# A change to a kernel

A Trainium2 kernel in raw Bass. Each change is traced through the code before it is run; then its result is given, and at the end why.

## The inputs

From the reference program:

~~~python
kernel_name = 'mk_decoder_postln_d1_seqx_r4_260e45'
~~~

The reference program's inputs, by name, type and shape:

~~~text
x: float32 [4, 512, 512]
ctx_1024: float32 [4, 512, 256]
L0_attn_w_qkv: float32 [512, 1536]
L0_attn_w_o: float32 [512, 512]
L0_xattn_Wq: float32 [128, 256]
L0_xattn_bq: float32 [128]
L0_xattn_Wk: float32 [128, 256]
L0_xattn_bk: float32 [128]
L0_ffn_w_gate: float32 [2048, 512]
L0_ffn_w_up: float32 [2048, 512]
L0_ffn_w_down: float32 [512, 2048]
~~~

## The kernel

This version passes the check below. Parts that the changes do not touch are left out, as marked.

~~~python
from contextlib import ExitStack
import numpy as np
import concourse.bass as bass
from concourse import mybir
F32 = mybir.dt.float32
F32R = mybir.dt.float32r
BF16 = mybir.dt.bfloat16
ALU = mybir.AluOpType
ACT = mybir.ActivationFunctionType
AX_X = mybir.AxisListType.X
P = 128
B, T, D = 4, 512, 512
# ... lines 13 to 16 left out
TT = T // P
KD = D // P
KC = C // P
FF = 2048
FT = FF // P
NS = FF // 512
LN_EPS = 1e-5
Q_EPS = 1e-5
QB = 128.0
ROUND = float(3 << 22)
# ... lines 27 to 29 left out
NTILES = B * T // P
# ... lines 31 to 48 left out
class Order:
    def __init__(self, names):
        self.names = list(names)
        self.place = {n: i + 1 for i, n in enumerate(self.names)}
        assert len(self.place) == len(self.names)
        self.n = len(self.names)
    def after(self, name, turn=0, primed=0):
        return turn * self.n + (self.place[name] + primed)
def wait_apart(eng, semaphore, value, passed):
    eng.wait_ge(semaphore, value)
    eng.sem_inc(passed, 1)
def prepare_weights(nc, io, const, w, scratch):
    with ExitStack() as ctx:
        def sb(name, shape, dt):
            return ctx.enter_context(nc.sbuf_tensor(name, shape, dt))
        def sem(name):
            return ctx.enter_context(nc.semaphore(name))
# ... lines 66 to 80 left out
        chain = sem("weights_chain")
# ... lines 82 to 133 left out
        def _(dve):
            links = [0]
            def link(ins):
                links[0] += 1
                ins.then_inc(chain, 1)
                dve.wait_ge(chain, links[0])
# ... lines 140 to 150 left out
            def make_ternary(k, buf):
# ... lines 152 to 154 left out
                if k == 2:
                    for r in range(KD):
                        cols = slice(r * FF, (r + 1) * FF)
# ... lines 158 to 173 left out
            for k, (name, buf, load) in enumerate(ffn):
# ... lines 175 to 177 left out
                dve.tensor_reduce(abs_sum[:, k:k + 1], raw[buf][:], AX_X, ALU.add,
                                  apply_absolute_value=True).then_inc(summed, 1)
# ... lines 180 to 182 left out
        def _(pe):
            a, b = CONST["ident"]
            ident = const["f32"][:, a:b]
# ... lines 186 to 192 left out
            for k, (name, _, _) in enumerate(ffn):
# ... lines 194 to 196 left out
                for n in range(NB):
# ... lines 198 to 200 left out
                    for j in range(8):
                        if name == "down":
                            jb, r = 2 * n + j // 4, j % 4
# ... lines 204 to 253 left out
    before = None
# ... lines 255 to 286 left out
def attention(nc, io, const, w, scratch):
# ... lines 288 to 293 left out
    with ExitStack() as ctx:
        def sb(name, shape, dt):
            return ctx.enter_context(nc.sbuf_tensor(name, shape, dt))
        def sem(name):
            return ctx.enter_context(nc.semaphore(name))
# ... lines 299 to 310 left out
        out_sb = sb("out_sb", [P, 2, D], F32)
# ... lines 312 to 315 left out
        stats = sb("stats", [P, TT, 6], F32)
        moments = sb("moments", [P, TT, 2], F32)
        rstd = sb("rstd", [P, TT], F32)
# ... lines 319 to 337 left out
        var_ready = sem("var_ready")
        power_ready = sem("power_ready")
        eps_added = sem("eps_added")
        rstd_ready = sem("rstd_ready")
# ... lines 342 to 344 left out
        passed = sem("waits_passed")
        chain = sem("attention_chain")
# ... lines 347 to 358 left out
        def _(sp):
            def load_stacks(b, g):
                for i in range(2):
# ... lines 362 to 364 left out
                    wait_emptied(sp, b, ("proj", g, i))
                    for j in range(HG):
                        rows = slice(DH * j, DH * (j + 1))
                        for place, half in enumerate(((0, 0, 1), (0, 1, 0))[i]):
                            sp.dma_start(stack[DH * place:DH * (place + 1), g % 2, i, j, :].bitcast(F32),
                                         stage[rows, i, half, :].bitcast(F32)).then_inc(stacks_loaded[g % 2], 16)
            def load_shift(b, g):
                wait_emptied(sp, b, ("mt", g))
                for half in range(2):
                    for j in range(HG):
                        sp.dma_start(stack[96 + half:97 + half, g % 2, 0, j, :].bitcast(F32),
                                     shift[j:j + 1, half, :].bitcast(F32)).then_inc(shift_loaded, 16)
            with sp.Fori(0, B) as b:
                sp.dma_start(ctx_sb[:], io["ctx"][bass.ds(b, 1), :, :].rearrange("o (t p) c -> p (o t) c", p=P)).then_inc(ctx_loaded, 16)
                sp.dma_start(x_sb[:], io["x"][bass.ds(b, 1), :, :].rearrange("o (t p) d -> p (o t) d", p=P)).then_inc(x_loaded, 16)
                for name, _ in items:
# ... lines 381 to 384 left out
                    if name[0] == "xm":
                        t = name[1]
                        wait_apart(sp, x2_ready, tiles.after(t, b), passed)
                        sp.dma_start(scratch["x2"][bass.ds(b * TT + t, 1), :, :].rearrange("o p d -> (o p) d"),
                                     out_sb[:, t % 2, :]).then_inc(x2_stored[t % 2], 16)
            for k in range(2):
                sp.wait_ge(x2_stored[k], 16 + 16 * B * TT // 2)
        @block.gpsimd
        def _(pool):
# ... lines 394 to 396 left out
            with pool.Fori(0, B) as b:
                for n in range(2 * TT):
                    t = n % TT
                    pool.wait_ge(var_ready, b * (2 * TT) + (n + 1))
                    pool.tensor_tensor(rstd[:, t:t + 1], moments[:, t, 1:2], eps[:], ALU.add).then_inc(eps_added, 1)
                    pool.wait_ge(eps_added, b * (2 * TT) + (n + 1))
                    pool.tensor_tensor(rstd[:, t:t + 1], rstd[:, t:t + 1], power[:], ALU.pow).then_inc(rstd_ready, 1)
        @block.scalar
        def _(act):
            with act.Fori(0, B) as b:
                for name, bank in items:
# ... lines 408 to 411 left out
                    if kind == "ctxT":
                        act.copy(ctxT[0][:, name[1], :], src[:, :]).then_inc(hi_ready, 1)
# ... lines 414 to 416 left out
                    if kind == "xT":
                        act.copy(xT[0][:, name[1], :], src[:, :]).then_inc(hi_ready, 1)
                    if kind == "proj":
                        g, i = name[1:]
                        act.copy(stage[:, i, 0, :], src[:, :]).then_inc(hi_ready, 1)
                    if kind == "mt":
                        act.copy(shift[:, 0, :], src[0:HG, :]).then_inc(hi_ready, 1)
                    if kind == "aT":
                        act.copy(aT[0][:, name[1], :], src[:, :]).then_inc(hi_ready, 1)
                    if kind == "x1T":
                        t = name[1]
                        act.copy(xT[0][:, :, t * P:(t + 1) * P],
                                 src[:, :].rearrange("p (c l) -> p c l", c=KD)).then_inc(hi_ready, 1)
                    if kind == "av_end":
                        act.wait_ge(o_ready, b * NG + (name[1] + 2))
                        act.copy(oT[:, 0, name[1], :], o_f32[:]).then_inc(hi_ready, 1)
                    if kind == "v":
                        t = name[1]
                        wait_full(act, b, name)
                        act.copy(v_sb[:, t, :], src[:, :]).then_inc(emptied[bank], 1)
                    if kind == "energy":
                        t = name[1]
                        act.wait_ge(x_max_ready, energies.after(name, b))
# ... lines 440 to 450 left out
        def _(dve):
# ... lines 452 to 454 left out
            for k in range(6):
                dve.sem_inc(emptied[k], 1)
            dve.sem_inc(o_ready, 1)
            for k in range(2):
                dve.sem_inc(x2_stored[k], 16)
            with dve.Fori(0, B) as b:
                links = [0]
                def link(ins):
                    links[0] += 1
                    ins.then_inc(chain, 1)
                    dve.wait_ge(chain, b * CHAIN + links[0])
                def lower(out, src, name):
                    dve.wait_ge(hi_ready, halves.after(name, b))
                    return dve.tensor_tensor(out[0], src, out[1], ALU.subtract)
                norms = [0]
                def layer_norm(t, out, value):
                    links[0] += 1
                    dve.bn_stats(stats[:, t, :], value).then_inc(chain, 1)
                    wait_apart(dve, chain, b * CHAIN + links[0], passed)
                    dve.bn_aggr(moments[:, t, :], stats[:, t, :]).then_inc(var_ready, 1)
                    norms[0] += 1
                    dve.wait_ge(rstd_ready, b * (2 * TT) + norms[0])
                    return dve.tensor_scalar(out, value, moments[:, t, 0:1], rstd[:, t:t + 1], ALU.subtract, ALU.mult)
                for name, bank in items:
# ... lines 479 to 484 left out
                    if kind == "xproj":
                        i = name[1]
                        dve.wait_ge(hi_ready, halves.after(name, b))
# ... lines 488 to 506 left out
                    if kind == "energy":
                        t = name[1]
                        wait_full(dve, b, name)
                        dve.tensor_reduce(x_neg_max[:, t:t + 1], src[:, :], AX_X, ALU.max, negate=True).then_inc(x_max_ready, 1)
# ... lines 511 to 513 left out
                        dve.tensor_scalar(e, e, x_inv[:, t:t + 1], None, ALU.mult).then_inc(x_norm_ready, 1)
                    if kind == "ms":
# ... lines 516 to 521 left out
                        dve.tensor_reduce(out, value, AX_X, ALU.max, negate=True).then_inc(emptied[bank], 1)
                    if kind == "av_end":
# ... lines 524 to 526 left out
                        dve.tensor_tensor(o_f32[:], ps[OB][:, :], den_inv[:], ALU.mult).then_inc(o_ready, 1)
                        lower((oT[:, 1, g, :], oT[:, 0, g, :]), o_f32[:], name).then_inc(o_lo_ready, 1)
                    if kind == "wo":
                        t = name[1]
                        wait_full(dve, b, name)
                        dve.tensor_tensor(x_sb[:, t, :], src[:, :], x_sb[:, t, :], ALU.add).then_inc(emptied[bank], 1)
                        wait_emptied(dve, b, name)
                        layer_norm(t, x_sb[:, t, :], x_sb[:, t, :]).then_inc(x1_ready, 1)
                    if kind == "xm":
# ... lines 536 to 538 left out
                        dve.tensor_tensor(out_sb[:, t % 2, :], src[:, :], x_sb[:, t, :], ALU.add).then_inc(emptied[bank], 1)
                        wait_emptied(dve, b, name)
                        layer_norm(t, out_sb[:, t % 2, :], out_sb[:, t % 2, :]).then_inc(x2_ready, 1)
                assert links[0] == CHAIN
        @block.tensor
        def _(pe):
            a, b_ = CONST["ident"]
            ident = const["f32"][:, a:b_]
            ident_b = const["ident_b"][:]
            pe.wait_ge(stack_ones, 2)
            with pe.Fori(0, B) as b:
# ... lines 550 to 553 left out
                def halves_of(pair, *index):
                    return [h[index] for h in pair]
                for name, bank in items:
                    kind = name[0]
                    out = ps[bank] if bank is not None else None
                    if bank is not None and kind not in ("av_end", "wo"):
                        pe.wait_ge(emptied[bank], banks[bank].after(name, b))
                    ins = None
                    if kind == "ctxT":
# ... lines 563 to 565 left out
                        for t in range(TT):
                            ins = pe.transpose(out[:, t * P:(t + 1) * P], ctx_sb[:, t, c * P:(c + 1) * P], ident)
                    if kind == "xproj":
                        i = name[1]
                        wait_emptied(pe, b, ("ctxT", KC - 2), ("ctxT", KC - 1))
                        for c in range(KC):
                            cols = slice((i * KC + c) * P, (i * KC + c + 1) * P)
                            ins = three_terms(out[:, :], [w["x_hi"][:, cols], w["x_lo"][:, cols]],
# ... lines 574 to 578 left out
                    if kind == "aT":
                        n = name[1]
                        pe.wait_ge(x_norm_ready, energies.after(("energy", TT - 1), b))
                        for t in range(TT):
                            ins = pe.transpose(out[:, t * P:(t + 1) * P], e_sb[:, t // 2, t % 2, n * P:(n + 1) * P], ident)
                    if kind == "xT":
# ... lines 585 to 587 left out
                        for t in range(TT):
                            ins = pe.transpose(out[:, t * P:(t + 1) * P], x_sb[:, t, c * P:(c + 1) * P], ident)
                    if kind == "proj":
                        g, i = name[1:]
                        cols = slice(i * D + g * P, i * D + (g + 1) * P)
                        wait_emptied(pe, b, ("xT", KD - 2), ("xT", KD - 1))
                        for c in range(KD):
                            ins = three_terms(out[:, :], [w["qkv_hi"][:, c, cols], w["qkv_lo"][:, c, cols]],
                                              [h[:, c, :] for h in xT], c == 0, c == KD - 1)
                    if kind == "v":
                        t = name[1]
                        wait_emptied(pe, b, ("xT", KD - 2), ("xT", KD - 1))
                        for c in range(KD):
                            ins = three_terms(out[:, :], [h[:, c, t * P:(t + 1) * P] for h in xT],
                                              [w["qkv_hi"][:, c, 2 * D:], w["qkv_lo"][:, c, 2 * D:]], c == 0, c == KD - 1)
                    if kind == "ms":
# ... lines 604 to 607 left out
                        for t in ((0, 1), (2,), (3,))[a]:
# ... lines 609 to 612 left out
                            ins = pe.matmul(out[:, lo:lo + m], ident_b, const["mask_s"][:, 0:m], start=False, stop=True)
                    if kind == "mt":
                        g = name[1]
                        wait_emptied(pe, b, ("ms", g, HG - 1, 1), ("ms", g, HG - 1, 2))
                        for t in range(TT):
                            ins = pe.transpose(out[0:HG, t * P:(t + 1) * P], neg_max[:, t, :], ident)
                    if kind == "st":
# ... lines 620 to 623 left out
                        for kt in ((0,), (1,), (2, 3))[a]:
# ... lines 625 to 628 left out
                            ins = pe.matmul(out[:, at:at + m], ident_b, const["mask_st"][:, 256 - m:256], start=False, stop=True)
                    if kind == "av":
# ... lines 631 to 637 left out
                        rows = slice(DH * j, DH * (j + 1))
# ... lines 639 to 646 left out
                    if kind in ("wo_a", "wo"):
                        t = name[1]
                        bk = bank_of[("wo", t)]
                        if kind == "wo_a":
                            pe.wait_ge(emptied[bk], banks[bk].after(("wo", t), b))
# ... lines 652 to 661 left out
                    if kind == "x1T":
                        t = name[1]
                        pe.wait_ge(x1_ready, tiles.after(t, b))
                        for c in range(KD):
                            ins = pe.transpose(out[:, c * P:(c + 1) * P], x_sb[:, t, c * P:(c + 1) * P], ident)
                    if kind == "xm":
                        t = name[1]
                        wait_emptied(pe, b, ("x1T", t))
                        for c in range(TT):
                            ins = three_terms(out[:, :], [h[:, c, t * P:(t + 1) * P] for h in xT],
                                              [h[:, c, :] for h in aT], c == 0, c == TT - 1)
                    if ins is not None:
                        ins.then_inc(full[bank], 1)
def feed_forward(nc, io, const, w, scratch):
    with ExitStack() as ctx:
        def sb(name, shape, dt):
            return ctx.enter_context(nc.sbuf_tensor(name, shape, dt))
        def sem(name):
            return ctx.enter_context(nc.semaphore(name))
        gate_w = sb("gate_w", [P, KD, FF], BF16)
        up_w = sb("up_w", [P, KD, FF], BF16)
        down_w = sb("down_w", [P, FT, D], BF16)
        x2 = sb("x2", [P, NTILES, D], F32)
        x2q_f = sb("x2q_f", [P, D], F32)
        x2q = sb("x2q", [P, D], BF16)
        x2qT = sb("x2qT", [P, KD, P], BF16)
        gated = sb("gated", [P, 2, 512], F32)
        inner = sb("inner", [P, 2, 512], F32)
# ... lines 690 to 696 stand in the diff
        row = sb("row", [P, 4, 8], F32)
        row2 = sb("row2", [P, 4, 8], F32)
        r_sb = sb("r_sb", [P, D], F32)
        out_sb = sb("ff_out", [P, 2, D], F32)
        stats = sb("ff_stats", [P, 6], F32)
        moments = sb("ff_moments", [P, 2], F32)
        rstd = sb("ff_rstd", [P, 1], F32)
        power = sb("ff_power", [P, 1], F32)
        eps = sb("ff_eps", [P, 1], F32)
        gu_ps = [ctx.enter_context(nc.psum_tensor(f"gu_ps{k}", [P, 2, 512], F32)) for k in range(2)]
        t1_ps = ctx.enter_context(nc.psum_tensor("t1_ps", [P, 512], F32))
        h1_ps = ctx.enter_context(nc.psum_tensor("h1_ps", [P, 512], F32))
        t2_ps = ctx.enter_context(nc.psum_tensor("t2_ps", [P, 512], F32))
        h2_ps = ctx.enter_context(nc.psum_tensor("h2_ps", [P, 512], F32))
# ... lines 711 to 719 stand in the diff
        t1_full, t1_free = sem("t1_full"), sem("t1_free")
        h1_full, h1_free = sem("h1_full"), sem("h1_free")
        t2_full, t2_free = sem("t2_full"), sem("t2_free")
        h2_full, h2_free = sem("h2_full"), sem("h2_free")
        y2qT_full, y2qT_free = sem("y2qT_full"), sem("y2qT_free")
        down_full, down_free = sem("down_full"), sem("down_free")
        y2_max = sem("y2_max")
        y2q_ready = sem("y2q_ready")
        var_ready = sem("ff_var_ready")
        eps_added = sem("ff_eps_added")
        power_ready = sem("ff_power_ready")
        rstd_ready = sem("ff_rstd_ready")
        out_ready = sem("out_ready")
# ... lines 733 to 770 stand in the diff
                    wait_apart(sp, out_ready, i + (t + 1), passed)
                    sp.dma_start(out_rows[bass.ds(i + t, 1), :, :].rearrange("o p d -> (o p) d"),
                                 out_sb[:, t, :]).then_inc(out_stored[t], 16)
            for t in range(2):
                sp.wait_ge(out_stored[t], 16 + 16 * NTILES // 2)
        @block.gpsimd
        def _(pool):
            pool.memset(eps[:], LN_EPS).then_inc(power_ready, 1)
            pool.memset(power[:], -0.5).then_inc(power_ready, 1)
            pool.wait_ge(power_ready, 2)
            with pool.Fori(0, NTILES) as i:
                pool.wait_ge(var_ready, i + 1)
                pool.tensor_tensor(rstd[:], moments[:, 1:2], eps[:], ALU.add).then_inc(eps_added, 1)
                pool.wait_ge(eps_added, i + 1)
# ... lines 785 to 847 stand in the diff
            def quantise_x2(i, k, first):
                c = lambda n: row[:, k, n:n + 1]
                x = x2[:, bass.ds(i, 1), :].rearrange("p o d -> p (o d)")
                at = i * N_QX
                step = [0]
                def link(ins):
                    step[0] += 1
                    ins.then_inc(x_chain, 1)
                    dve.wait_ge(x_chain, at + step[0])
                link(dve.tensor_reduce(c(0), x, AX_X, ALU.max, apply_absolute_value=True))
                link(dve.tensor_scalar(c(0), c(0), Q_EPS, None, ALU.max))
                link(dve.reciprocal(c(1), c(0)))
                link(dve.tensor_scalar(c(1), c(1), QB, None, ALU.mult))
# ... lines 861 to 945 stand in the diff
            passes(dve, body)
        @block.tensor
        def _(pe):
            a, b = CONST["ident"]
            ident = const["f32"][:, a:b]
            ident_b = const["ident_b"][:]
            a, b = CONST["h128"]
# ... lines 953 to 1057 stand in the diff
        def sb(name, shape, dt):
            return ctx.enter_context(nc.sbuf_tensor(name, shape, dt))
        const = {"f32": sb("const_f32", [P, NCONST], F32), "ident_b": sb("ident_b", [P, P], BF16),
                 "mask_s": sb("mask_s", [P, 256], BF16), "mask_st": sb("mask_st", [P, 256], BF16),
                 "ones32": sb("ones32", [P, DH], F32)}
        w = {"inv": sb("w_inv", [P, 4], F32), "scale": sb("w_scale", [P, 4], F32), "bias": sb("bias", [P, 2], F32)}
        scratch = {"gate": nc.dram_tensor("gate_ternary", (P, KD * FF), BF16).ap(),
                   "up": nc.dram_tensor("up_ternary", (P, KD * FF), BF16).ap(),
                   "down": nc.dram_tensor("down_ternary", (P, FT * D), BF16).ap(),
                   "x2": nc.dram_tensor("x2_rows", (NTILES, P, D), F32).ap()}
        with ExitStack() as inner:
            for name, shape in (("qkv", [P, KD, 3 * D]), ("o", [P, KD, D]), ("x", [P, 2 * C])):
                for half in ("hi", "lo"):
                    w[f"{name}_{half}"] = inner.enter_context(nc.sbuf_tensor(f"w_{name}_{half}", shape, F32R))
            prepare_weights(nc, io, const, w, scratch)
            attention(nc, io, const, w, scratch)
        feed_forward(nc, io, const, w, scratch)
_INS = ["x", "ctx_1024", "L0_attn_w_qkv", "L0_attn_w_o", "L0_xattn_Wq", "L0_xattn_bq", "L0_xattn_Wk", "L0_xattn_bk",
        "L0_ffn_w_gate", "L0_ffn_w_up", "L0_ffn_w_down"]
_SHORT = ["x", "ctx", "w_qkv", "w_o", "Wq", "bq", "Wk", "bk", "gate", "up", "down"]
def kernel(**inputs):
    import numpy as _np
    import concourse.bacc as _bacc
    from concourse import mybir as _mybir
    from concourse.bass_utils import run_bass_kernel_spmd as _run
    nc = _bacc.Bacc("TRN2", target_bir_lowering=False, num_devices=1)
    arrays, io = {}, {}
    for name, short in zip(_INS, _SHORT):
        a = _np.ascontiguousarray(inputs[name])
# ... lines 1087 to 1094 left out
~~~

## The check

Each version is built for the chip and then run in the instruction-level simulator with its race detector on. The run must end, and the outputs must be finite and agree with the reference within bounds. A version can fail by a data race, a semaphore race, a deadlock, NaN or inf, wrong values, a read of memory that it has not written, or a refusal by the build. The simulator fills memory that was never written with NaN and refuses most reads of bytes that still belong to an earlier tile.

## Change 1, to the kernel above

~~~diff
--- before.py
+++ after.py
@@ -690,7 +690,7 @@
         innerT = sb("innerT", [P, 2, 512], F32)
         y1 = sb("y1", [P, 2, FF], F32)
         y1T = sb("y1T", [P, 2, 512], F32)
-        y2 = sb("y2", [P, FF], F32)
+        y2 = sb("y2", [P, 2, FF], F32)
         y2q = sb("y2q", [P, FF], BF16)
         y2qT = sb("y2qT", [P, FF], BF16)
         amax = sb("amax", [P, 2, 8], F32)
@@ -711,9 +711,10 @@
         x2qT_ps = t1_ps[:, 0:256].bitcast(BF16)
         y2qT_ps = t2_ps[:, :].bitcast(BF16)
         down_ps = h2_ps
-        ffn_loaded = sem("ffn_loaded")
+        ffn_loaded = [sem(f"ffn_loaded{k}") for k in range(2)]
         x2_loaded = [sem(f"x2_loaded{k}") for k in range(2)]
         x2q_ready = sem("x2q_ready")
+        xT_full, xT_free = sem("xT_full"), sem("xT_free")
         gu_full = sem("gu_full")
         gate_read = sem("gate_read")
         inner_ready = sem("inner_ready")
@@ -733,38 +734,33 @@
         out_stored = [sem(f"out_stored{k}") for k in range(2)]
         factor_kept = sem("factor_kept")
         passed = sem("ff_waits_passed")
-        chain = sem("ff_chain")
         x_chain = sem("x_chain")
+        y_chain = sem("y_chain")
+        s_chain = sem("s_chain")
         N_QX = 7
-        N_BACK = 9
-        t1_order = Order(["x2qT"] + [("t1", n) for n in range(NS)])
-        h1_order = Order([("h1", n) for n in range(NS)])
-        gu_order = Order(range(NS))
+        N_QY = 8
         out_rows = io["out"].rearrange("b (t p) d -> (b t) p d", p=P)
+        LAG = 3
         def passes(eng, body):
-            body(0, 0, True, False, False)
-            body(1, 1, True, True, False)
+            def lone(i):
+                body(i, i % 2, *[0 <= i - lag < NTILES for lag in (-1, 0, 1, 2, 3)])
+            for i in range(LAG):
+                lone(i)
             with eng.Fori(1, NTILES // 2 - 1) as pair:
-                body(pair * 2, 0, True, True, True)
-                body(pair * 2 + 1, 1, True, True, True)
-            body(NTILES - 2, 0, True, True, True)
-            body(NTILES - 1, 1, True, True, True)
-            body(NTILES, 0, False, True, True)
-            body(NTILES + 1, 1, False, False, True)
-        def of_tile(order, name, tile, primed=0):
-            return tile * order.n + (order.place[name] + primed)
-        def of_mid(n, i, primed=0):
-            return i * NS + (n + 1 - NS + primed)
-        def of_back(n, i, per):
-            return i * per + (n + 1 - 2 * per)
+                body(pair * 2 + 1, 1, True, True, True, True, True)
+                body(pair * 2 + 2, 0, True, True, True, True, True)
+            for i in range(NTILES - 1, NTILES + LAG):
+                lone(i)
+        def after(per, tile, n=0):
+            return tile * per + (n + 1)
         block = ctx.enter_context(nc.Block())
         @block.sync
         def _(sp):
             sp.dma_start(x2[:, 0:1, :], scratch["x2"][0:1].rearrange("n p d -> p n d")).then_inc(x2_loaded[0], 16)
-            sp.dma_start(gate_w[:].rearrange("p c n -> p (c n)"), scratch["gate"]).then_inc(ffn_loaded, 16)
-            sp.dma_start(up_w[:].rearrange("p c n -> p (c n)"), scratch["up"]).then_inc(ffn_loaded, 16)
-            sp.dma_start(down_w[:].rearrange("p c n -> p (c n)"), scratch["down"]).then_inc(ffn_loaded, 16)
+            sp.dma_start(gate_w[:].rearrange("p c n -> p (c n)"), scratch["gate"]).then_inc(ffn_loaded[0], 16)
+            sp.dma_start(up_w[:].rearrange("p c n -> p (c n)"), scratch["up"]).then_inc(ffn_loaded[0], 16)
             sp.dma_start(x2[:, 1:, :], scratch["x2"][1:].rearrange("n p d -> p n d")).then_inc(x2_loaded[1], 16)
+            sp.dma_start(down_w[:].rearrange("p c n -> p (c n)"), scratch["down"]).then_inc(ffn_loaded[1], 16)
             with sp.Fori(0, NTILES // 2) as pair:
                 i = pair * 2
                 for t in range(2):
@@ -785,63 +781,71 @@
                 pool.tensor_tensor(rstd[:], rstd[:], power[:], ALU.pow).then_inc(rstd_ready, 1)
         @block.scalar
         def _(act):
-            def body(i, k, front, mid, back):
-                def copy_t1(n):
-                    act.wait_ge(t1_full, of_tile(t1_order, ("t1", n), i))
-                    act.copy(innerT[:, n % 2, :], t1_ps[:, :]).then_inc(t1_free, 1)
-                def copy_t2(n):
-                    act.wait_ge(t2_full, of_mid(n, i))
-                    act.copy(y1T[:, n % 2, :], t2_ps[:, :]).then_inc(t2_free, 1)
-                def copy_h2(n):
-                    act.wait_ge(h2_full, of_mid(n, i))
-                    if n == 0 and back:
-                        act.wait_ge(y2q_ready, i - 1)
-                    act.copy(y2[:, n * 512:(n + 1) * 512], h2_ps[:, :]).then_inc(h2_free, 1)
+            def copy_x2qT(tile):
+                act.wait_ge(xT_full, after(1, tile))
+                act.copy(x2qT[:].rearrange("p c n -> p (c n)"), x2qT_ps).then_inc(xT_free, 1)
+            def copy_t1(tile, n):
+                act.wait_ge(t1_full, after(NS, tile, n))
+                act.copy(innerT[:, n % 2, :], t1_ps[:, :]).then_inc(t1_free, 1)
+            def copy_t2(tile, n):
+                act.wait_ge(t2_full, after(NS, tile, n))
+                act.copy(y1T[:, n % 2, :], t2_ps[:, :]).then_inc(t2_free, 1)
+            def copy_y2qT(tile, n):
+                act.wait_ge(y2qT_full, after(2, tile, n))
+                act.copy(y2qT[:, n * 1024:(n + 1) * 1024], y2qT_ps).then_inc(y2qT_free, 1)
+            def body(i, k, has_next, has_0, has_1, has_2, has_3):
+                o = 1 - k
+                def copy_h2(tile, half, n, older):
+                    act.wait_ge(h2_full, after(NS, tile, n))
+                    if n == 0 and older:
+                        act.wait_ge(y2q_ready, after(1, tile - 2))
+                    act.copy(y2[:, half, n * 512:(n + 1) * 512], h2_ps[:, :]).then_inc(h2_free, 1)
                 def silu(n):
-                    act.wait_ge(gu_full, of_tile(gu_order, n, i))
+                    act.wait_ge(gu_full, after(NS, i, n))
                     act.wait_ge(inner_ready, i * NS + (n + 1))
                     act.activation(gated[:, n % 2, :], gu_ps[n % 2][:, 0, :], ACT.Silu,
                                    scale=row[:, k, 3:4]).then_inc(gate_read, 1)
-                if front:
-                    act.wait_ge(t1_full, of_tile(t1_order, "x2qT", i))
-                    act.copy(x2qT[:].rearrange("p c n -> p (c n)"), x2qT_ps).then_inc(t1_free, 1)
+                if has_0:
                     silu(0)
-                if mid:
-                    copy_t2(0)
-                if back:
-                    for n in range(2):
-                        act.wait_ge(y2qT_full, of_back(n, i, 2))
-                        act.copy(y2qT[:, n * 1024:(n + 1) * 1024], y2qT_ps).then_inc(y2qT_free, 1)
-                if front:
+                if has_3:
+                    copy_y2qT(i - 3, 1)
+                if has_1:
+                    copy_t1(i - 1, 3)
+                if has_2:
+                    copy_t2(i - 2, 2)
+                if has_0:
                     silu(1)
-                if mid:
-                    copy_h2(0)
-                    copy_t2(1)
-                if front:
-                    copy_t1(0)
+                if has_2:
+                    copy_h2(i - 2, k, 2, False)
+                    copy_t2(i - 2, 3)
+                if has_0:
+                    copy_t1(i, 0)
+                if has_2:
+                    copy_h2(i - 2, k, 3, False)
+                if has_0:
                     silu(2)
-                if mid:
-                    copy_h2(1)
-                    copy_t2(2)
-                if front:
-                    copy_t1(1)
+                if has_1:
+                    copy_t2(i - 1, 0)
+                if has_0:
+                    copy_t1(i, 1)
+                if has_1:
+                    copy_h2(i - 1, o, 0, has_3)
+                if has_0:
                     silu(3)
-                if mid:
-                    copy_h2(2)
-                    copy_t2(3)
-                if front:
-                    copy_t1(2)
-                if mid:
-                    copy_h2(3)
-                if front:
-                    copy_t1(3)
+                if has_next:
+                    copy_x2qT(i + 1)
+                if has_1:
+                    copy_t2(i - 1, 1)
+                if has_0:
+                    copy_t1(i, 2)
+                if has_1:
+                    copy_h2(i - 1, o, 1, False)
+                if has_2:
+                    copy_y2qT(i - 2, 0)
+            copy_x2qT(0)
             passes(act, body)
         @block.vector
         def _(dve):
-            dve.sem_inc(t1_free, 1)
-            dve.sem_inc(h1_free, 1)
-            dve.sem_inc(t2_free, 1)
-            dve.sem_inc(h2_free, 1)
             dve.sem_inc(inner_ready, 2)
             for t in range(2):
                 dve.sem_inc(out_stored[t], 16)
@@ -861,85 +865,93 @@
                 link(dve.tensor_scalar(x2q_f[:], x, c(1), ROUND, ALU.mult, ALU.add))
                 link(dve.reciprocal(c(2), c(1)))
                 if not first:
-                    dve.wait_ge(t1_full, of_tile(t1_order, "x2qT", i - 1))
+                    dve.wait_ge(xT_full, after(1, i - 1))
                 dve.tensor_scalar(c(3), c(2), w["inv"][:, 0:1], None, ALU.mult)
                 link(dve.tensor_scalar(c(4), c(2), w["inv"][:, 1:2], FWHT_SCALE, ALU.mult, ALU.mult))
                 dve.tensor_scalar(x2q[:], x2q_f[:], -ROUND, QB - 1.0, ALU.add, ALU.min).then_inc(x2q_ready, 1)
                 assert step[0] == N_QX
-            def body(i, k, front, mid, back):
+            def body(i, k, has_next, has_0, has_1, has_2, has_3):
                 o = 1 - k
+                def inner_product(n):
+                    dve.wait_ge(gate_read, after(NS, i, n))
+                    if n >= 2:
+                        dve.wait_ge(t1_full, after(NS, i, n - 2))
+                    elif has_1:
+                        dve.wait_ge(t1_full, after(NS, i - 1, n + 2))
+                    dve.tensor_tensor(inner[:, n % 2, :], gu_ps[n % 2][:, 1, :], gated[:, n % 2, :],
+                                      ALU.mult).then_inc(inner_ready, 1)
+                def copy_h1(tile, half, n):
+                    dve.wait_ge(h1_full, after(NS, tile, n))
+                    dve.tensor_copy(y1[:, half, :].rearrange("p (b t j) -> p t b j", t=FT, j=8)[:, 4 * n:4 * n + 4],
+                                    h1_ps[:, :].rearrange("p (t b j) -> p t b j", t=4, j=8)).then_inc(h1_free, 1)
+                def maximum(tile, half, n):
+                    dve.wait_ge(h2_free, after(NS, tile, n))
+                    dve.tensor_reduce(amax[:, half, n:n + 1], y2[:, half, n * 512:(n + 1) * 512], AX_X, ALU.max,
+                                      apply_absolute_value=True).then_inc(y2_max, 1)
+                step = [0]
                 def link(ins):
                     step[0] += 1
-                    ins.then_inc(chain, 1)
-                    dve.wait_ge(chain, (i - 2) * N_BACK + step[0])
-                step = [0]
-                def inner_product(n):
-                    dve.wait_ge(gate_read, i * NS + (n + 1))
-                    if n >= 2:
-                        dve.wait_ge(t1_full, of_tile(t1_order, ("t1", n - 2), i))
-                    dve.tensor_tensor(inner[:, n % 2, :], gu_ps[n % 2][:, 1, :], gated[:, n % 2, :],
-                                      ALU.mult).then_inc(inner_ready, 1)
-                def copy_h1(n):
-                    dve.wait_ge(h1_full, of_tile(h1_order, ("h1", n), i))
-                    dve.tensor_copy(y1[:, k, :].rearrange("p (b t j) -> p t b j", t=FT, j=8)[:, 4 * n:4 * n + 4],
-                                    h1_ps[:, :].rearrange("p (t b j) -> p t b j", t=4, j=8)).then_inc(h1_free, 1)
-                def maximum(n):
-                    dve.wait_ge(h2_free, of_mid(n, i, primed=1))
-                    dve.tensor_reduce(amax[:, o, n:n + 1], y2[:, n * 512:(n + 1) * 512], AX_X, ALU.max,
-                                      apply_absolute_value=True).then_inc(y2_max, 1)
-                if mid:
+                    ins.then_inc(y_chain, 1)
+                    dve.wait_ge(y_chain, (i - 2) * N_QY + step[0])
+                if has_0:
+                    inner_product(0)
+                if has_1:
                     dve.tensor_copy(row2[:, o, 4:5], row[:, o, 4:5]).then_inc(factor_kept, 1)
-                if back:
+                if has_2:
+                    maximum(i - 2, k, 1)
+                if has_1:
+                    copy_h1(i - 1, o, 2)
+                if has_3:
+                    dve.wait_ge(down_full, after(1, i - 3))
+                    dve.scalar_tensor_tensor(out=r_sb[:], in0=down_ps[:, :], scalar=row2[:, o, 2:3],
+                                             in1=x2[:, bass.ds(i - 3, 1), :].rearrange("p o d -> p (o d)"),
+                                             op0=ALU.mult, op1=ALU.add).then_inc(down_free, 1)
+                    dve.wait_ge(down_free, after(1, i - 3))
+                    dve.bn_stats(stats[:], r_sb[:]).then_inc(s_chain, 1)
+                    wait_apart(dve, s_chain, after(1, i - 3), passed)
+                    dve.bn_aggr(moments[:], stats[:]).then_inc(var_ready, 1)
+                if has_0:
+                    inner_product(1)
+                if has_next:
+                    if has_1:
+                        dve.wait_ge(factor_kept, after(1, i - 1))
+                    quantise_x2(i + 1, o, False)
+                if has_2:
+                    maximum(i - 2, k, 2)
+                if has_1:
+                    copy_h1(i - 1, o, 3)
+                if has_3:
+                    dve.wait_ge(out_stored[o], (i - 3 - o) * 8 + 16)
+                    dve.wait_ge(rstd_ready, after(1, i - 3))
+                    dve.tensor_scalar(out_sb[:, o, :], r_sb[:], moments[:, 0:1], rstd[:], ALU.subtract,
+                                      ALU.mult).then_inc(out_ready, 1)
+                if has_2:
+                    maximum(i - 2, k, 3)
+                if has_0:
+                    inner_product(2)
+                if has_2:
                     c = lambda n: row2[:, k, n:n + 1]
-                    dve.wait_ge(y2_max, (i - 1) * NS)
+                    dve.wait_ge(y2_max, after(NS, i - 2, NS - 1))
                     link(dve.tensor_reduce(c(0), amax[:, k, 0:NS], AX_X, ALU.max))
                     link(dve.tensor_scalar(c(0), c(0), c(4), Q_EPS, ALU.mult, ALU.max))
                     link(dve.reciprocal(c(1), c(0)))
                     link(dve.tensor_scalar(c(1), c(1), QB, None, ALU.mult))
                     link(dve.tensor_scalar(c(3), c(1), c(4), None, ALU.mult))
-                    link(dve.tensor_scalar(y2[:], y2[:], c(3), ROUND, ALU.mult, ALU.add))
-                    dve.tensor_scalar(y2q[:], y2[:], -ROUND, QB - 1.0, ALU.add, ALU.min).then_inc(y2q_ready, 1)
+                    link(dve.tensor_scalar(y2[:, k, :], y2[:, k, :], c(3), ROUND, ALU.mult, ALU.add))
+                if has_0:
+                    copy_h1(i, k, 0)
+                if has_2:
+                    if has_3:
+                        dve.wait_ge(y2qT_full, after(2, i - 3, 1))
+                    dve.tensor_scalar(y2q[:], y2[:, k, :], -ROUND, QB - 1.0, ALU.add, ALU.min).then_inc(y2q_ready, 1)
                     link(dve.reciprocal(c(2), c(1)))
                     link(dve.tensor_scalar(c(2), c(2), w["inv"][:, 2:3], None, ALU.mult))
-                if front:
-                    inner_product(0)
-                    inner_product(1)
-                if back:
-                    dve.wait_ge(down_full, of_back(0, i, 1))
-                    dve.scalar_tensor_tensor(out=r_sb[:], in0=down_ps[:, :], scalar=row2[:, k, 2:3],
-                                             in1=x2[:, bass.ds(i - 2, 1), :].rearrange("p o d -> p (o d)"),
-                                             op0=ALU.mult, op1=ALU.add).then_inc(down_free, 1)
-                    dve.wait_ge(down_free, of_back(0, i, 1))
-                    step[0] += 1
-                    dve.bn_stats(stats[:], r_sb[:]).then_inc(chain, 1)
-                    wait_apart(dve, chain, (i - 2) * N_BACK + step[0], passed)
-                    dve.bn_aggr(moments[:], stats[:]).then_inc(var_ready, 1)
-                if front:
-                    inner_product(2)
-                    copy_h1(0)
-                if back:
-                    dve.wait_ge(out_stored[k], (i - k) * 8)
-                    dve.wait_ge(rstd_ready, i - 1)
-                    dve.tensor_scalar(out_sb[:, k, :], r_sb[:], moments[:, 0:1], rstd[:], ALU.subtract,
-                                      ALU.mult).then_inc(out_ready, 1)
-                if mid:
-                    maximum(0)
-                if front:
-                    copy_h1(1)
-                    if not (isinstance(i, int) and i == NTILES - 1):
-                        quantise_x2(i + 1, o, False)
+                    assert step[0] == N_QY
+                if has_1:
+                    maximum(i - 1, o, 0)
+                if has_0:
                     inner_product(3)
-                if mid:
-                    maximum(1)
-                if front:
-                    copy_h1(2)
-                if mid:
-                    maximum(2)
-                    maximum(3)
-                if front:
-                    copy_h1(3)
-                if back:
-                    assert step[0] == N_BACK
+                    copy_h1(i, k, 1)
             dve.wait_ge(x2_loaded[0], 16)
             quantise_x2(0, 0, True)
             dve.wait_ge(x2_loaded[1], 16)
@@ -953,105 +965,127 @@
             h128 = const["f32"][:, a:b]
             a, b = CONST["h16"]
             h16 = const["f32"][:, a:b]
-            pe.wait_ge(ffn_loaded, 48)
-            def body(i, k, front, mid, back):
+            def turn_x2q(tile, older):
+                pe.wait_ge(x2q_ready, after(1, tile))
+                if older:
+                    pe.wait_ge(t1_free, after(NS, tile - 1, 1))
+                for c in range(KD):
+                    ins = pe.transpose(x2qT_ps[:, c * P:(c + 1) * P], x2q[:, c * P:(c + 1) * P], ident_b)
+                ins.then_inc(xT_full, 1)
+            def body(i, k, has_next, has_0, has_1, has_2, has_3):
+                o = 1 - k
                 def gate_up(n):
                     if n == 0:
-                        pe.wait_ge(t1_free, of_tile(t1_order, "x2qT", i, primed=1))
+                        pe.wait_ge(xT_free, after(1, i))
                     pe.wait_ge(inner_ready, i * NS + (n + 1))
                     for which, weight in enumerate((gate_w, up_w)):
                         for c in range(KD):
                             ins = pe.matmul(gu_ps[n % 2][:, which, :], x2qT[:, c, :], weight[:, c, n * 512:(n + 1) * 512],
                                             start=(c == 0), stop=(c == KD - 1))
                     ins.then_inc(gu_full, 1)
-                def turn_inner(n):
-                    pe.wait_ge(inner_ready, i * NS + (n + 3))
-                    pe.wait_ge(t1_free, of_tile(t1_order, ("t1", n), i))
+                def turn_inner(tile, n, first=False):
+                    pe.wait_ge(inner_ready, after(NS, tile, n) + 2)
+                    if not first:
+                        pe.wait_ge(t1_free, tile * NS + n)
+                    if n == 2 and has_next:
+                        pe.wait_ge(xT_free, after(1, tile + 1))
                     for j in range(4):
                         ins = pe.transpose(t1_ps[:, j * P:(j + 1) * P], inner[:, n % 2, j * P:(j + 1) * P], ident)
                     ins.then_inc(t1_full, 1)
-                def transform_128(n):
-                    pe.wait_ge(t1_free, of_tile(t1_order, ("t1", n), i, primed=1))
-                    pe.wait_ge(h1_free, of_tile(h1_order, ("h1", n), i))
+                def transform_128(tile, n, first=False):
+                    pe.wait_ge(t1_free, after(NS, tile, n))
+                    if not first:
+                        pe.wait_ge(h1_free, tile * NS + n)
                     for j in range(4):
                         ins = pe.matmul(h1_ps[:, j * P:(j + 1) * P], innerT[:, n % 2, j * P:(j + 1) * P], h128,
                                         start=True, stop=True)
                     ins.then_inc(h1_full, 1)
-                def turn_y1(n):
+                def turn_y1(tile, half, n, first=False):
                     if n == 0:
-                        pe.wait_ge(h1_free, of_tile(h1_order, ("h1", NS - 1), i - 1, primed=1))
-                    if n == 1 and back:
-                        pe.wait_ge(y2qT_free, of_back(1, i, 2))
-                    else:
-                        pe.wait_ge(t2_free, of_mid(n - 1, i, primed=1))
+                        pe.wait_ge(h1_free, after(NS, tile, NS - 1))
+                    if n == 2 and has_3:
+                        pe.wait_ge(y2qT_free, after(2, tile - 1, 1))
+                    elif not first:
+                        pe.wait_ge(t2_free, tile * NS + n)
                     for j in range(4):
                         jb = 4 * n + j
-                        ins = pe.transpose(t2_ps[:, j * P:(j + 1) * P], y1[:, 1 - k, jb * P:(jb + 1) * P], ident)
+                        ins = pe.transpose(t2_ps[:, j * P:(j + 1) * P], y1[:, half, jb * P:(jb + 1) * P], ident)
                     ins.then_inc(t2_full, 1)
-                def transform_16(n):
-                    pe.wait_ge(t2_free, of_mid(n, i, primed=1))
-                    if n == 0 and back:
-                        pe.wait_ge(down_free, of_back(0, i, 1))
-                    else:
-                        pe.wait_ge(h2_free, of_mid(n - 1, i, primed=1))
+                def transform_16(tile, n, first=False):
+                    pe.wait_ge(t2_free, after(NS, tile, n))
+                    if n == 2 and has_3:
+                        pe.wait_ge(down_free, after(1, tile - 1))
+                    elif not first:
+                        pe.wait_ge(h2_free, tile * NS + n)
                     for j in range(4):
                         ins = pe.matmul(h2_ps[:, j * P:(j + 1) * P], y1T[:, n % 2, j * P:(j + 1) * P], h16,
                                         start=True, stop=True)
                     ins.then_inc(h2_full, 1)
-                if front:
-                    pe.wait_ge(x2q_ready, i + 1)
-                    pe.wait_ge(t1_free, of_tile(t1_order, "x2qT", i))
-                    for c in range(KD):
-                        ins = pe.transpose(x2qT_ps[:, c * P:(c + 1) * P], x2q[:, c * P:(c + 1) * P], ident_b)
-                    ins.then_inc(t1_full, 1)
-                    gate_up(0)
-                if mid:
-                    turn_y1(0)
-                if back:
-                    pe.wait_ge(y2q_ready, i - 1)
-                    for n in range(2):
-                        if n == 0:
-                            pe.wait_ge(t2_free, of_mid(0, i, primed=1) if mid else of_mid(-1, i, primed=1))
-                        else:
-                            pe.wait_ge(y2qT_free, of_back(0, i, 2))
-                        for j in range(8):
-                            cols = slice((8 * n + j) * P, (8 * n + j + 1) * P)
-                            ins = pe.transpose(y2qT_ps[:, j * P:(j + 1) * P], y2q[:, cols], ident_b)
-                        ins.then_inc(y2qT_full, 1)
-                if front:
-                    gate_up(1)
-                if back:
-                    pe.wait_ge(y2qT_free, of_back(1, i, 2))
-                    pe.wait_ge(h2_free, of_mid(-1, i, primed=1))
+                def turn_y2q(tile, n):
+                    if n == 0:
+                        pe.wait_ge(y2q_ready, after(1, tile))
+                        pe.wait_ge(t2_free, after(NS, tile + 1, 1) if has_1 else after(NS, tile, NS - 1))
+                    else:
+                        pe.wait_ge(y2qT_free, after(2, tile, 0))
+                    for j in range(8):
+                        cols = slice((8 * n + j) * P, (8 * n + j + 1) * P)
+                        ins = pe.transpose(y2qT_ps[:, j * P:(j + 1) * P], y2q[:, cols], ident_b)
+                    ins.then_inc(y2qT_full, 1)
+                def down(tile):
+                    pe.wait_ge(y2qT_free, after(2, tile, 1))
+                    pe.wait_ge(h2_free, after(NS, tile + 1, 1) if has_2 else after(NS, tile, NS - 1))
                     for n in range(FT):
                         ins = pe.matmul(down_ps[:, :], y2qT[:, n * P:(n + 1) * P], down_w[:, n, :],
                                         start=(n == 0), stop=(n == FT - 1))
                     ins.then_inc(down_full, 1)
-                if mid:
-                    transform_16(0)
-                    turn_y1(1)
-                if front:
-                    turn_inner(0)
+                if has_0:
+                    gate_up(0)
+                if has_2 and not has_3:
+                    pe.wait_ge(ffn_loaded[1], 16)
+                if has_3:
+                    turn_y2q(i - 3, 1)
+                if has_1:
+                    transform_128(i - 1, 2)
+                    turn_inner(i - 1, 3)
+                if has_3:
+                    down(i - 3)
+                if has_2:
+                    turn_y1(i - 2, k, 2)
+                if has_0:
+                    gate_up(1)
+                if has_2:
+                    transform_16(i - 2, 2)
+                    turn_y1(i - 2, k, 3)
+                if has_1:
+                    transform_128(i - 1, 3)
+                if has_0:
+                    turn_inner(i, 0, not has_1)
+                if has_2:
+                    transform_16(i - 2, 3)
+                if has_0:
                     gate_up(2)
-                if mid:
-                    transform_16(1)
-                    turn_y1(2)
-                if front:
-                    transform_128(0)
-                    turn_inner(1)
+                if has_1:
+                    turn_y1(i - 1, o, 0, not has_2)
+                if has_0:
+                    transform_128(i, 0, not has_1)
+                    turn_inner(i, 1)
+                if has_1:
+                    transform_16(i - 1, 0, not has_2)
+                if has_0:
                     gate_up(3)
-                if mid:
-                    transform_16(2)
-                    turn_y1(3)
-                if front:
-                    transform_128(1)
-                    turn_inner(2)
-                if mid:
-                    transform_16(3)
-                if front:
-                    transform_128(2)
-                    turn_inner(3)
-                    transform_128(3)
+                if has_next:
+                    turn_x2q(i + 1, True)
+                if has_1:
+                    turn_y1(i - 1, o, 1)
+                if has_0:
+                    transform_128(i, 1)
+                    turn_inner(i, 2)
+                if has_1:
+                    transform_16(i - 1, 1)
+                if has_2:
+                    turn_y2q(i - 2, 0)
+            pe.wait_ge(ffn_loaded[0], 32)
+            turn_x2q(0, False)
             passes(pe, body)
 def decoder_layer(nc, io):
     with ExitStack() as ctx:
~~~

### Trace

1. Hunks in order.
- `y2` becomes `[P, 2, FF]`.
- `ffn_loaded` becomes a pair; `xT_full`/`xT_free` are new.
- `chain` splits into `y_chain` and `s_chain`; the `Order` tables go. `passes` runs bodies 0..2, a loop, then 15..18. `down_w` loads last.
- ACT: separate copies for x2qT, t1, t2, y2qT, h2, in a new order.
- DVE: the four `*_free` primings go. The body is reordered over lags 0 to 3, with a new `factor_kept` wait.
- PE: `turn_x2q`, `turn_y2q` and `down` are new functions. The shared banks remain t1/x2qT, t2/y2qT, h2/down.

2. Trip counts. NTILES = 4·512/128 = 16. The loop `Fori(1, 7)` gives i = 3,4 … 13,14 with all flags true: i=3 has tile 0 at lag 3, i=14 has tile 15 next. Lone bodies are 0,1,2 and 15..18. `k` is 1 for odd i, matching `i % 2`. Every tile meets every lag once.

3. Space. `y2` grows 8 KiB per partition. The three weights are 48 KiB, x2 32, y1 16, y2 16 and the rest about 35, so far below the roughly 208 KiB usable that the Trainium skill's SBUF page gives. PSUM stays at 4 + 4 banks.

4. Bank t1. The PE order is inner(i,0), inner(i,1), x2qT(i+1), inner(i,2), then inner(i,3) in body i+1. `turn_x2q` waits `t1_free, after(NS, tile - 1, 1)` = 4i+2, so the copy of (i,1) is done. `turn_inner` n=2 waits `xT_free, after(1, tile + 1)`. n=3 waits 4i+3. Tile 0 skips its t1 wait, but `gate_up(0)` before it waited `xT_free >= 1`. At i=15 there is no next tile and 4·15+2 suffices. Counts start at 0, consistent with the removed priming.

5. x2qT in SBUF. Could `copy_x2qT(i + 1)` overwrite weights that `gate_up(3)` still reads? It waits `xT_full`, raised by transposes after `gate_up(3)` on PE; the Trainium skill's TensorE page says matmuls complete in program order. Closed.

6. inner, innerT, gated. `inner_product(n)` waits t1_full of n-2, or of (i-1, n+2), with x2qT no longer counted in that semaphore. `turn_inner` waits 4·tile+n+3, where two primings remain: product n is done. innerT[n%2]: turn_inner(i,2) follows transform_128(i,0), (i-1,3) follows (i-1,1), (i,0) follows (i-1,2), and (i,1) follows (i-1,3). The copy that waits on each turn therefore overwrites a slot already read.

7. h1 and y1. `transform_128` waits `h1_free, tile*NS+n`; first is true only at i=0. DVE copies run (i-1,2), (i-1,3), (i,0), (i,1), in count order. The y1 view interleaves across the whole row, so copy_h1(i,0) needs turn_y1(i-2,3) finished. It waits h1_full(i,0), whose matmuls follow that turn in body i. turn_y1(tile,0) waits all four copies.

8. Bank t2. The order is y2q(i-3,1), y1(i-2,2), y1(i-2,3), y1(i-1,0), y1(i-1,1), y2q(i-2,0). y1 n=2 waits `y2qT_free, after(2, tile - 1, 1)` = 2(i-3)+2. y2q n=0 waits t2_free of (i-1,1), or at i=17 waits 64. At i=2 the branch is t2_free >= 2. y1T slots: turn_y1(i-2,3) follows transform_16(i-2,1), and the other three are likewise behind their readers.

9. Bank h2. `down(i-3)` waits h2_free of (i-2,1), or 64 at i=18. transform_16 n=2 waits `down_free, after(1, tile - 1)`, so the DVE residual read is over before PE writes and before ACT reads. No two engines meet in that bank.

10. y2, amax, y2q. `copy_h2(i - 1, o, 0, has_3)` waits y2q_ready i-2, which is tile i-3, the same half. `maximum` waits h2_free of its own copy. Before the reduce, the y2_max increments are exactly 4(i-1): (i-2,0) came in body i-1 and 1..3 in body i. The wait equals that. y_chain: six links, then two, N_QY = 8. y2q is overwritten only after `y2qT_full, after(2, i - 3, 1)`. y2qT halves are overwritten after turns that follow `down(i-3)` on PE.

11. row2 column 4. The copy in bodies 15 and 16 has no `factor_kept` wait after it, since has_next is false. Can bodies 16 and 17 read it stale? The y_chain links after the copy in the same body are completed by later DVE instructions and waited on; the PSUM page calls the VectorE queue strict FIFO. Those waits cover the copy. For i ≤ 14 the wait is i, and copies made by then are i.

12. Norm. r_sb was read by the output op of body i-1, and the y_chain links after it close that. s_chain is i-2 with one increment per tile. out_sb slot o is the parity of tile i-3; the wait gives 16 for tiles 0 and 1, 32 for tile 2, matching the priming plus one store. Pool's var_ready count is unchanged, one per tile.

13. Loads. PE waits `ffn_loaded[0]` 32, both DMAs complete. `ffn_loaded[1]` 16 is waited only in body 2, before the first down in body 3. x2_loaded[1] is waited before `passes` on DVE.

14. Deadlock, middle trip. G0 needs xT_free(i) from the previous body. down needs y2qT(i-3,1), copied right after silu 0. transform_16(i-2,2) needs the residual op, which is behind copy_h1(i-1,2), already issued by PE. turn_y1(i-1,0) needs copy_h1(i-1,3), behind inner_product(1), quantise and maximum 2; ACT's silu 1 and copy_h2 2 feed those. turn_inner(i,2) needs xT_free(i+1): ACT reaches it after copy_h2(i-1,0) and silu 3, both fed by earlier PE work. y2q_ready(i-2) needs copy_h1(i,0), fed by transform_128(i,0). No cycle.

15. Ends. Body 0: G2 needs inner_ready 3, from product 0, and transform_128(0,1) needs h1_free 1. Body 16 turns (15,3); body 17 does tile 15 at n=2,3 and y2q n=0; body 18 does n=1, down and store. All counts are met.

16. Weighing. No fault was found. The riskiest new access is the single t1 bank with x2qT between inner 1 and 2, closed by `pe.wait_ge(xT_free, after(1, tile + 1))`; next the double y2, closed by the y2q_ready wait. What remains open is only the detector's view of same-engine ordering in step 11. The forecast is a pass.

Verdict before the run: it passes the check (chance of passing: 88 in 100).

### Result

The version passed the check.

## Why change 1 passed

A near version failed with a data race:

~~~text
RaceCondition: Single-core race (core 0)
READ(down_w) without proper synchronization with prior op WRITE(down_w) that updates ffn_loaded1 to 16, but this READ only waited on ffn_loaded1 >= 0. The prior op is SDMA packets on HWDGE queue of SP (qSPDynamicHW) engines 0,1,2,3,4,5,6,7,8,9,10,11,12,13,14,15 (#553 on engine 0).
Prior Instruction I-2673 :  SP DMACopy out=[dt.bfloat16@down_w_set:[[8192, 128], [1, 8192]]] in=[dt.bfloat16@down_ternary_set:[[8192, 128], [1, 8192]]] queue=qSPDynamicHW mode=Copy oob_is_err=True cce_op=AluOpType.bypass single_packet=False ant_dge_precooked=True  update:S[ffn_loaded1]+=16
[cut]
~~~

From that version to this one:

~~~diff
--- before.py
+++ after.py
@@ -1033,6 +1033,4 @@
                     ins.then_inc(y2qT_full, 1)
                 def down(tile):
-                    if isinstance(tile, int) and tile == 0:
-                        pe.wait_ge(ffn_loaded[1], 16)
                     pe.wait_ge(y2qT_free, after(2, tile, 1))
                     pe.wait_ge(h2_free, after(NS, tile + 1, 1) if has_2 else after(NS, tile, NS - 1))
@@ -1043,4 +1041,6 @@
                 if has_0:
                     gate_up(0)
+                if has_2 and not has_3:
+                    pe.wait_ge(ffn_loaded[1], 16)
                 if has_3:
                     turn_y2q(i - 3, 1)
~~~

The place most easily broken is the first read of `down_w`. Its load now comes last and raises `ffn_loaded[1]`, while PE's opening `pe.wait_ge(ffn_loaded[0], 32)` covers only the gate and up loads. PE needs one wait on `ffn_loaded[1]` before `down(0)`, placed where the builder emits it.

`passes` emits bodies 0 to 2 with Python integers, then enters `eng.Fori(1, NTILES // 2 - 1)`. `down(0)` runs in body 3, the loop's first trip, so its argument is `pair * 2 + 1 - 3`, an expression on the loop variable. In the near version, `if isinstance(tile, int) and tile == 0:` is therefore false at every emission, and the wait is never emitted. The message agrees: the read of `down_w` "only waited on ffn_loaded1 >= 0" against the write by I-2673 that "updates ffn_loaded1 to 16".

The passing version tests flags instead: `if has_2 and not has_3:`. `has_2` holds for bodies 2 to 17 and `has_3` for 3 to 18, so only body 2 qualifies. It is emitted before the loop, and PE passes the wait once, ahead of every `down`.

The rule comes from the code and the message. The Trainium skill's DMA page adds that only the full count of 16 means the data landed.

The trace in hindsight. The forecast was right. Step 13 decided it: the `ffn_loaded[1]` wait sits "only in body 2, before the first down in body 3", which is the line the near version lacked in effect.

One number in a step needs its wait named. Step 8: "At i=2 the branch is t2_free >= 2". That is the wait of `turn_y1` at n=2, where `has_3` is false and `tile * NS + n` is 2; for `turn_y2q` at i=2, `has_1` is true and the tile is 0, so `after(NS, tile + 1, 1)` is 1·4 + 2 = 6. The conclusion stands, since 2 is the count after the copy of (0,1) and 6 is the count after the copy of (1,1).

Step 3's "the rest about 35" leaves out the constants, because `NCONST` is not printed. The pass settles the doubt left in step 16 about the detector's view of step 11; it settles nothing about the chip.

To carry over. When a load gets its own semaphore and its first reader sits inside a dynamic loop, check that the guard placing the wait is true at some body the builder emits: a test for a Python integer tile need not hold for an index built from the loop variable.
